# A change to a kernel

A Trainium2 kernel in Tile for eight cores. Each change is traced through the code before it is run; then its result is given, and at the end why.

## The inputs

From the reference program:

~~~python
kernel_name = 'mk_rec_standalone_d1_rec_9f20fc'
def setup_float32(seed: int = 0):
    np.random.seed(seed)
    _w = jnp.asarray
    def _rec_inputs():
        import jax
        import jax.numpy as jnp
        _rk = jax.random.key(0)
        r_sparse_embedding = -9.29491e-06 + 0.100016 * jax.random.normal(jax.random.fold_in(_rk, 1), (1024, 39, 64), jnp.float32)
        return r_sparse_embedding
    r_sparse_embedding = _rec_inputs()
    def _L0_rec_setup():
        import jax, jax.numpy as jnp
        import numpy as np
        B, F, E = (2048, 39, 64)
        HID = [64, 64, 64]
        def _cin_layer(Xk, X0, W, b):
            O = W.shape[0]
            Hk, Fdim = (Xk.shape[1], X0.shape[1])
            Wr = W.reshape(O, Hk, Fdim)
            return jnp.einsum('bhe,bfe,ohf->boe', Xk, X0, Wr) + b[None, :, None]
        key = jax.random.key(0)
        ks = jax.random.split(key, 10)
        x = jax.random.normal(ks[0], (B, F, E), dtype=jnp.float32) * 0.1
        in0, in12 = (F * F, F * HID[0])
        W0 = jax.random.normal(ks[1], (HID[0], in0), dtype=jnp.float32) * 0.02
        b0 = jnp.zeros((HID[0],), dtype=jnp.float32)
        W1 = jax.random.normal(ks[2], (HID[1], in12), dtype=jnp.float32) * 0.02
        b1 = jnp.zeros((HID[1],), dtype=jnp.float32)
        W2 = jax.random.normal(ks[3], (HID[2], in12), dtype=jnp.float32) * 0.02
        b2 = jnp.zeros((HID[2],), dtype=jnp.float32)
        fc_w = jax.random.normal(ks[4], (1, sum(HID)), dtype=jnp.float32) * 0.05
        fc_b = jnp.zeros((1,), dtype=jnp.float32)
        return {'sparse_embedding': x, 'W0': W0, 'b0': b0, 'W1': W1, 'b1': b1, 'W2': W2, 'b2': b2, 'fc_w': fc_w, 'fc_b': fc_b}
    _L0_rec_all = _L0_rec_setup()
    _L0_rec_in = {k: v for k, v in _L0_rec_all.items() if k in ('W0', 'b0', 'W1', 'b1', 'W2', 'b2', 'fc_w', 'fc_b', )}
    del _L0_rec_all
    return {
        "r_sparse_embedding": r_sparse_embedding,
        "L0_rec_W0": _L0_rec_in["W0"],
        "L0_rec_b0": _L0_rec_in["b0"],
        "L0_rec_W1": _L0_rec_in["W1"],
        "L0_rec_b1": _L0_rec_in["b1"],
        "L0_rec_W2": _L0_rec_in["W2"],
        "L0_rec_b2": _L0_rec_in["b2"],
        "L0_rec_fc_w": _L0_rec_in["fc_w"],
        "L0_rec_fc_b": _L0_rec_in["fc_b"],
    }
def setup_inputs():
    return {k: jnp.asarray(v).astype(jnp.bfloat16) for k, v in setup_float32(0).items()}
~~~

## The kernel

This version passes the check below.

~~~python
import concourse.bass as bass
from concourse import mybir
from concourse.masks import make_identity
BF = mybir.dt.bfloat16
F32 = mybir.dt.float32
MUL = mybir.AluOpType.mult
ADD = mybir.AluOpType.add
AF = mybir.ActivationFunctionType
AX = mybir.AxisListType
F, E, H = 39, 64, 64
NB = 128
N = NB * E
CH = [1024, 1024, 2048, 2048, 2048]
C0 = [sum(CH[:i]) for i in range(len(CH))]
SUB = [(c, o, min(1024, w)) for c, w in enumerate(CH) for o in range(0, w, 1024)]
NS = len(SUB)
SH = [(0, 0, 0), (22, 28, 34), (7, 16, 25), (3, 18, 33)]
PAIRS = [(0, 1), (1, 2), (0, 2), (0, 3), (1, 3), (2, 3)]
ONES = float.fromhex("0x1.007f00p+0")
R3 = 3 * F
XR = 73
def pack_runs(i, k):
    pos = []
    for j in range(3):
        d, a = (SH[k][j] - SH[i][j]) % F, SH[i][j]
        if d > 19:
            d, a = F - d, SH[k][j]
        pos.append((d, a))
    (d0, a0), (d1, a1), (d2, a2) = pos
    if d1 - d0 == d2 - d1 and a1 - a0 == a2 - a1:
        return [(0, 3, d0, a0, d1 - d0, a1 - a0)]
    if (d1 - d0) * 77 + a1 - a0 >= 0:
        return [(0, 2, d0, a0, d1 - d0, a1 - a0), (2, 1, d2, a2, 0, 0)]
    return [(0, 1, d0, a0, 0, 0), (1, 2, d1, a1, d2 - d1, a2 - a1)]
def input_shard_spec():
    return {"r_sparse_embedding": (("core_a", "core_b", "hbm"), None, None)}
def kernel(tc, ins, outs):
    nc = tc.nc
    x = ins["r_sparse_embedding"]
    W0, W1, W2 = ins["L0_rec_W0"], ins["L0_rec_W1"], ins["L0_rec_W2"]
    b0, b1, b2 = ins["L0_rec_b0"], ins["L0_rec_b1"], ins["L0_rec_b2"]
    fcw_d, fcb_d = ins["L0_rec_fc_w"], ins["L0_rec_fc_b"]
    out = outs[0]
    xv = x.rearrange("b f e -> f b e")
    xds = [nc.dram_tensor(f"xd{c}", [2 * F if c > 1 else XR, w], BF) for c, w in enumerate(CH)]
    def xrows(c, dims, first):
        w = CH[c]
        return bass.AP(tensor=xds[c][:].tensor, offset=first * w, ap=[[s * w, n] for s, n in dims] + [[1, w]])
    with (
        tc.sbuf_pool(name="const", bufs=1) as cp,
        tc.sbuf_pool(name="res", bufs=1) as rp,
        tc.sbuf_pool(name="work", bufs=3) as wp,
        tc.sbuf_pool(name="prods", bufs=4) as qp_,
        tc.psum_pool(name="ps", bufs=7) as pp,
        tc.psum_pool(name="pf", bufs=1) as pf,
        tc.manual_schedule(),
    ):
        V, G, A, SP = nc.vector, nc.gpsimd, nc.scalar, nc.sync
        T = [rp.tile([128, 4, w], BF, name=f"T{c}") for c, w in enumerate(CH)]
        Y = rp.tile([115, N // 2], BF, name="Y")
        PQ = cp.tile([NB, 12, E], BF, name="PQ")
        pd = nc.dram_tensor("pd", [12, N], BF)
        def ones(eng, ap):
            eng.memset(ap.bitcast(F32), ONES)
        def xcols(c):
            return xv[:, C0[c] // E : (C0[c] + CH[c]) // E, :]
        def x_xd(c):
            for r, n in ((0, F), (F, XR - F)):
                SP.dma_start(out=xds[c][r : r + n, :].rearrange("f (b e) -> f b e", e=E), in_=xcols(c)[0:n])
        def x_T(c):
            SP.dma_start(out=T[c][0:F, 0, :].rearrange("f (b e) -> f b e", e=E), in_=xcols(c))
        def T_xd(c, lo=0, hi=2048):
            src = T[c][0:F, 0, lo:hi]
            w, n = CH[c], hi - lo
            SP.dma_start(
                out=bass.AP(tensor=xds[c][:].tensor, offset=lo, ap=[[w, F], [F * w, 2], [1, n]]),
                in_=bass.AP(tensor=src.tensor, offset=src.offset, ap=[[src.ap[0][0], F], [0, 2], [1, n]]),
            )
        def xd_T(c, i, lo, hi):
            w = CH[c]
            def src(dims, first):
                return bass.AP(
                    tensor=xds[c][:].tensor, offset=first * w + lo, ap=[[k * w, n] for k, n in dims] + [[1, hi - lo]]
                )
            if i == 4:
                SP.dma_start(out=T[c][R3:128, 0:3, lo:hi], in_=src([(1, 11), (13, 3)], 0))
            elif i == 0 and c > 1:
                SP.dma_start(out=T[c][F:R3, 0, lo:hi], in_=src([(0, 2), (1, F)], 0))
            else:
                q = SH[i]
                SP.dma_start(out=T[c][0:R3, i, lo:hi], in_=src([(q[1] - q[0], 3), (1, F)], q[0]))
        def x_PQ(h):
            b = slice(64 * h, 64 * h + 64)
            SP.dma_start(
                out=PQ[b, 0:6, :].rearrange("b (i k) e -> b i (k e)", k=2),
                in_=bass.AP(
                    tensor=x[:, :, :].tensor, offset=(64 * h * F + 11) * E, ap=[[F * E, 64], [13 * E, 3], [1, 2 * E]]
                ),
            )
        def prod_pq(h):
            s = slice(64 * h, 64 * h + 64)
            for lo, hi, b in ((0, 4, 2), (4, 6, 0)):
                G.tensor_tensor(PQ[s, 6 + lo : 6 + hi, :], PQ[s, lo:hi, :], PQ[s, b : b + hi - lo, :], MUL)
        def PQ_pd(k, n=1):
            SP.dma_start(
                out=pd[:, 2048 * k : 2048 * (k + n)].rearrange("r (b e) -> b r e", e=E), in_=PQ[32 * k : 32 * (k + n)]
            )
        def pd_Y(k, n=1, eng=SP):
            for p in range(2):
                src = pd[:, 2048 * k : 2048 * (k + n)].rearrange("r (k p n) -> p r k n", p=2, n=1024)[p]
                r = 64 * p + F
                eng.dma_start(
                    out=Y[r : r + 12, 1024 * k : 1024 * (k + n)].rearrange("r (k n) -> r k n", n=1024), in_=src
                )
        w0f = cp.tile([H, F * F], BF, name="w0f")
        w2f = cp.tile([128, H * F // 2], BF, name="w2f")
        w1f = cp.tile([H, H * F], BF, name="w1f")
        fcw = cp.tile([128, 3], BF, name="fcw")
        bv = cp.tile([128, 3], BF, name="bv")
        fcb = cp.tile([1, 1], BF, name="fcb")
        warm_in = cp.tile([128, 512], BF, name="warm_in")
        V.memset(warm_in[:], 0.0)
        warm_ps = pp.tile([128, 512], F32, name="warm_ps", tag="a")
        def spin(n, cols=512):
            for _ in range(n):
                nc.tensor.matmul(warm_ps[:, 0:cols], lhsT=warm_in[:, 0:128], rhs=warm_in[:, 0:cols], start=True, stop=True)
        spin(9)
        x_xd(0)
        SP.dma_start(out=w0f[:], in_=W0[:, :])
        SP.dma_start(
            out=w2f[:], in_=bass.AP(tensor=W2[:, :].tensor, offset=0, ap=[[H * F // 2, 2], [H * F, H], [1, H * F // 2]])
        )
        SP.dma_start(out=w1f[:], in_=W1[:, :])
        for h in range(2):
            G.dma_start(
                out=fcw[H * h : H * h + H, :], in_=fcw_d[:, :].rearrange("a (l o) -> o (a l)", o=H),
                allow_slow_non_contiguous=True,
            )
        G.dma_start(out=bv[:, 0:1], in_=bass.AP(tensor=b0[:].tensor, offset=0, ap=[[0, 2], [1, H], [1, 1]]))
        G.dma_start(out=bv[0:H, 1:2], in_=b1[:].unsqueeze(1))
        G.dma_start(out=bv[0:H, 2:3], in_=b2[:].unsqueeze(1))
        G.dma_start(out=fcb[:], in_=fcb_d[:].unsqueeze(1))
        warm = cp.tile([1, 2], F32, name="warm")
        V.memset(warm[:], 1.0)
        A.activation(warm[0:1, 0:1], warm[0:1, 1:2], AF.Square)
        ident = cp.tile([128, 128], BF, name="ident")
        PWq = cp.tile([H, 7, 128], BF, name="PWq")
        PWr = cp.tile([H, 7, 128], BF, name="PWr")
        Z = cp.tile([128, 95], BF, name="Z")
        V.memset(Z[:], 0.0)
        V.memset(PWq[:, 3:7, :], 0.0)
        V.memset(PWr[:, 6, :], 0.0)
        ones(V, T[0][96:128, 3, :])
        sel = cp.tile([128, 2], BF, name="sel")
        V.memset(sel[:], 0.0)
        V.memset(sel[0:64, 0:1], 1.0)
        V.memset(sel[64:128, 1:2], 1.0)
        self_ = cp.tile([128, 2], F32, name="self_")
        V.tensor_copy(self_[:], sel[:])
        VV = cp.tile([H, R3], BF, name="VV")
        V.memset(VV[:], 0.0)
        khl = cp.tile([1, 2, 128], BF, name="khl")
        one64 = cp.tile([1, 64], BF, name="one64")
        V.memset(khl[:], 0.0)
        V.memset(one64[:], 1.0)
        make_identity(nc, ident[:])
        ones(V, T[1][96:128, 3, :])
        rest = [T[c][96:128, 3, o : o + 1024] for c in range(2, len(CH)) for o in range(0, CH[c], 1024)]
        for a in rest[:3]:
            ones(G, a)
        xd_T(0, 0, 0, 1024)
        xd_T(0, 4, 0, 1024)
        xd_T(0, 1, 0, 1024)
        xd_T(0, 2, 0, 1024)
        x_xd(1)
        x_T(2)
        xd_T(0, 3, 0, 1024)
        x_PQ(0)
        xd_T(1, 0, 0, 1024)
        xd_T(1, 4, 0, 1024)
        T_xd(2, 0, 1024)
        xd_T(1, 1, 0, 1024)
        xd_T(1, 2, 0, 1024)
        T_xd(2, 1024, 2048)
        xd_T(1, 3, 0, 1024)
        xd_T(2, 0, 0, 1024)
        xd_T(2, 4, 0, 1024)
        xd_T(2, 1, 0, 1024)
        xd_T(2, 2, 0, 1024)
        w1t = cp.tile([H, F, H], BF, name="w1t")
        w1v = w1f[:].rearrange("h (k f) -> h f k", f=F)
        G.tensor_copy(w1t[:, 24:39, :], w1v[:, 24:39, :])
        def make_D(S, D, cpy):
            st, pitch, o0 = S[:].tensor, S[:].ap[0][0], S[:].offset
            V.tensor_tensor(
                D[:, :, 0:39],
                bass.AP(tensor=st, offset=o0 + 1, ap=[[pitch, H], [1, 19], [60, 39]]),
                bass.AP(tensor=st, offset=o0 + 59, ap=[[pitch, H], [59, 19], [60, 39]]),
                ADD,
            )
            cpy(D[:, :, 39:77], D[:, :, 0:38])
        def pack(S, D, PW, lin, engs):
            st, pitch, o0 = S[:].tensor, S[:].ap[0][0], S[:].offset
            dt, dp, d0 = D[:].tensor, D[:].ap[0][0], D[:].offset
            wt, wp_, w6 = PW[:].tensor, PW[:].ap[0][0], PW[:].offset + 6 * 128
            def twice(col, step, dims, src, first, sdims):
                return (
                    bass.AP(tensor=wt, offset=w6 + col, ap=[[wp_, H], [step, 2]] + dims),
                    bass.AP(tensor=src.tensor, offset=src.offset + first, ap=[src.ap[0], [0, 2]] + sdims),
                )
            def tiles(ts):
                return [
                    (
                        PW[:, t, F * j : F * (j + n)].rearrange("h (j f) -> h j f", f=F),
                        bass.AP(tensor=dt, offset=d0 + (d - 1) * 77 + a, ap=[[dp, H], [sd * 77 + sa, n], [1, F]]),
                    )
                    for t in ts
                    for j, n, d, a, sd, sa in pack_runs(*PAIRS[t])
                ]
            c13 = d0 + 12 * 77
            groups = [tiles(range(3)), tiles(range(3, 6))]
            groups[0].append((PW[:, 0:3, R3:128], bass.AP(tensor=dt, offset=c13, ap=[[dp, H], [13, 3], [1, 11]])))
            groups[1].append(twice(45, 64, [[2, 3], [1, 2]], D[:], 12 * 77 + 11, [[13, 3], [1, 2]]))
            groups[1].append(twice(0, 64, [[1, F]], S[:], 0, [[60, F]]))
            if lin:
                ln = o0 + 58
                groups[1].append(
                    (PW[:, 3:6, R3:128], bass.AP(tensor=st, offset=ln, ap=[[pitch, H], [13 * 59, 3], [59, 11]]))
                )
                groups[1].append(twice(39, 64, [[2, 3], [1, 2]], S[:], 58 + 11 * 59, [[13 * 59, 3], [59, 2]]))
            for cps in groups:
                for n, (o, i) in enumerate(cps):
                    e = engs[n % len(engs)]
                    (e.copy if e is A else e.tensor_copy)(o, i)
                yield
        def transpose_w(PW, L, name, cpy):
            ps = pw[name]
            for t in range(7):
                nc.tensor.transpose(ps[:, t, :], PW[:, t, :], ident[0:H, 0:H])
            cpy(L[:], ps[:])
        pw = {}
        Lq = cp.tile([128, 7, H], BF, name="Lq")
        Lr = cp.tile([128, 7, H], BF, name="Lr")
        Dq = cp.tile([H, 19, 77], BF, name="Dq")
        Dr = cp.tile([H, 19, 77], BF, name="Dr")
        Sq = cp.tile([H, 58, 59], BF, name="Sq")
        Sr = cp.tile([H, 58, 59], BF, name="Sr")
        w0v = w0f[:].rearrange("o (f g) -> o f g", g=F)
        V.tensor_copy(Z[0:H, 31:32], fcw[0:H, 2:3])
        V.tensor_copy(Z[H:128, 63:64], fcw[H:128, 2:3])
        Vx = cp.tile([H, 59], BF, name="Vx")
        V.tensor_copy(Vx[:, 58:59], fcw[0:H, 1:2])
        bias = cp.tile([128, 2], F32, name="bias")
        V.tensor_copy(bias[:, 1:2], fcw[:, 0:1])
        A.copy(Sq[:, 0:39, 39:58], w0v[:, :, 0:19])
        V.tensor_copy(Sq[:, 0:39, 0:39], w0v)
        V.tensor_copy(bias[:, 0:1], bv[:, 0:1])
        V.tensor_copy(Sq[:, 39:58, 0:39], Sq[:, 0:19, 0:39])
        vp = pp.tile([H, F], F32, name="vp", tag="a")
        for h in range(H // 2):
            nc.tensor.matmul(
                vp[:], lhsT=Z[:, 31 - h : 95 - h], rhs=w2f[:, F * h : F * h + F], start=h == 0, stop=h == H // 2 - 1
            )
        A.copy(Vx[:, 0:39], vp[:])
        A.copy(Vx[:, 39:58], vp[:, 0:19])
        A.copy(w1t[:, 8:24, :], w1v[:, 8:24, :])
        make_D(Sq, Dq, V.tensor_copy)
        V.tensor_copy(
            bass.AP(tensor=VV[:].tensor, offset=VV[:].offset, ap=[VV[:].ap[0], [78, 2], [1, F]]),
            bass.AP(tensor=Vx[:].tensor, offset=Vx[:].offset, ap=[Vx[:].ap[0], [0, 2], [1, F]]),
        )
        list(pack(Sq, Dq, PWq, False, [V]))
        P, ps, sb = {}, {}, {}
        fy = pf.tile([128, 64 + NB], F32, name="fy")
        fin, yp = fy[:, 0:64], fy[0:1, 64 : 64 + NB]
        cvec = cp.tile([R3, 1], BF, name="cvec")
        kst = cp.tile([1, 1], F32, name="kst")
        nc.tensor.matmul(fin, lhsT=warm_in[:, 0:128], rhs=warm_in[:, 0:64], start=True, stop=False)
        def order(s):
            return (0, 1, 2, 3, 4, 5) if s in (1, 2, 3, 4, 5) else (1, 2, 0, 3, 4, 5)
        def vec(s, ts=None):
            ts = ts or order(s)
            c, o, w = SUB[s]
            if s not in P:
                P[s] = qp_.tile([128, 6, 1024], BF, name="P")
            for n in ts:
                i, k = PAIRS[n]
                e = G if n == {0: 0, 6: 5}.get(s) else V
                cuts = [(e, 0, w)]
                if s < 6 and n == 5 or s in (1, 2) and n == 2:
                    cuts = [(G, 0, w // 2), (V, w // 2, w)]
                for e, a, z in cuts:
                    e.tensor_tensor(P[s][:, n, a:z], T[c][:, i, o + a : o + z], T[c][:, k, o + a : o + z], MUL)
        def squares(s):
            c, o, w = SUB[s]
            r = 64 * (s % 2)
            A.activation(Y[r : r + F, s // 2 * 1024 : s // 2 * 1024 + w], T[c][0:F, 0, o : o + w], AF.Square)
        started = set()
        def bank(nm, s):
            if (nm, s) not in ps:
                ps[nm, s] = pp.tile([128, 512], F32, name="m" + nm, tag="a")
            return ps[nm, s]
        def mm(s, nm, ts=None, last=False):
            c, o, w = SUB[s]
            hw = w // 2
            L = Lq if nm == "q" else Lr
            p = bank(nm, s)
            for n in ts or order(s):
                st = (nm, s) not in started
                started.add((nm, s))
                for hf in range(2):
                    nc.tensor.matmul(
                        p[64 * hf : 64 * hf + 64, 0:hw], lhsT=L[:, n, :], rhs=P[s][:, n, hf * hw : hf * hw + hw],
                        start=st, stop=last and n == 5,
                    )
        def mm2(s, last=False):
            for n in order(s):
                mm(s, "q", [n], last)
                mm(s, "r", [n], last)
        def half_passes(k, rparts=None):
            for nm, L in (("q", Lq), ("r", Lr)):
                for s in (2 * k, 2 * k + 1):
                    hw, st = 512, ("q", s) not in started if nm == "q" else ("r", s) not in started
                    started.add((nm, s))
                    rows = slice(64 * (s % 2), 64 * (s % 2) + 51)
                    parts = rparts if rparts and s % 2 and nm == "r" else [(bank(nm, s), 0, hw)]
                    for p, a, n in parts:
                        for hf in range(2):
                            y = 1024 * k + hf * hw + a
                            nc.tensor.matmul(
                                p[64 * hf : 64 * hf + 64, 0:n], lhsT=L[rows, 6, :], rhs=Y[rows, y : y + n],
                                start=st, stop=not st,
                            )
        def linear(s):
            c, o, w = SUB[s]
            for k in range(w // 128):
                b = (C0[c] + o) // 128 + k
                a = o + 128 * k
                nc.tensor.matmul(fin[:, b : b + 1], lhsT=T[c][0:R3, 0, a : a + 128], rhs=cvec[:], start=False, stop=False)
        def evac(s, nm):
            hw = SUB[s][2] // 2
            sb[nm, s] = wp.tile([128, 512], BF, name="s" + nm)
            k = 0 if nm == "q" else 1
            A.activation(sb[nm, s][:, 0:hw], ps[nm, s][:, 0:hw], AF.Identity, bias=bias[:, k : k + 1])
        def prod(s, eng):
            hw = SUB[s][2] // 2
            sb["p", s] = qp_.tile([128, 512], BF, name="pr")
            eng.tensor_tensor(sb["p", s][:, 0:hw], sb["q", s][:, 0:hw], sb["r", s][:, 0:hw], MUL)
        def finish(s, p=None, ks=None, m=128):
            c, o, w = SUB[s]
            p = p or sb["p", s]
            for k in ks or range(w // 256):
                b = (C0[c] + o) // 128 + k
                for r in range(0, 128, m):
                    nc.tensor.matmul(
                        fin[r : r + m, b : b + w // 256 + 1 : w // 256],
                        lhsT=p[:, 128 * k + r : 128 * k + r + m], rhs=sel[:], start=False, stop=False,
                    )
        def qmm(g):
            n = min(8, F - 8 * g)
            qp = pp.tile([H, 8, 59], F32, name=f"qp{g}", tag="a")
            for i in range(n):
                nc.tensor.matmul(qp[:, i, :], lhsT=w1t[:, 8 * g + i, :] if g else w1v[:, i, :], rhs=Vx[:], start=True, stop=True)
            (V.tensor_copy if g == 2 else A.copy)(Sr[:, 8 * g : 8 * g + n, :], qp[:, 0:n, :])
        for nm in "qr":
            pw[nm] = pp.tile([128, 7, H], BF, name="pw" + nm, tag="a")
        cb = pp.tile([R3, 2], F32, name="cb", tag="a")
        qmm(0)
        qmm(1)
        G.tensor_copy(Sr[:, 39:55, 0:39], Sr[:, 0:16, 0:39])
        qmm(2)
        nc.tensor.matmul(cb[:, 0:1], lhsT=VV[:], rhs=bv[0:H, 1:2], start=True, stop=True)
        nc.tensor.matmul(cb[0:1, 1:2], lhsT=bv[0:H, 1:2], rhs=fcw[0:H, 1:2], start=True, stop=False)
        nc.tensor.matmul(cb[0:1, 1:2], lhsT=bv[0:H, 2:3], rhs=fcw[0:H, 2:3], start=False, stop=True)
        G.tensor_copy(Sr[:, 55:58, 0:39], Sr[:, 16:19, 0:39])
        qmm(3)
        qmm(4)
        transpose_w(PWq, Lq, "q", A.copy)
        squares(0)
        vec(0, [0, 1])
        make_D(Sr, Dr, V.tensor_copy)
        list(pack(Sr, Dr, PWr, True, [V, A]))
        vec(0, [2, 3, 4, 5])
        spin(2)
        mm(0, "q", [1])
        spin(3)
        for t in range(7):
            nc.tensor.transpose(pw["r"][:, t, :], PWr[:, t, :], ident[0:H, 0:H])
        for lo, hi in ((0, 3), (3, 7)):
            A.copy(Lr[:, lo:hi, :], pw["r"][:, lo:hi, :])
        mm(0, "q", [0])
        mm(0, "r", [1, 0])
        for n in (2, 3, 4, 5):
            mm(0, "q", [n])
            mm(0, "r", [n])
        squares(1)
        fcbf = cp.tile([1, 1], F32, name="fcbf")
        G.tensor_copy(fcbf[:], fcb[:])
        prod_pq(0)
        vec(1)
        PQ_pd(0, 2)
        xd_T(2, 3, 0, 1024)
        x_T(3)
        xd_T(2, 4, 1024, 2048)
        xd_T(2, 0, 1024, 2048)
        xd_T(2, 1, 1024, 2048)
        pd_Y(0, 2)
        xd_T(2, 2, 1024, 2048)
        T_xd(3, 0, 1024)
        xd_T(2, 3, 1024, 2048)
        x_T(4)
        T_xd(3, 1024, 2048)
        x_PQ(1)
        xd_T(3, 4, 0, 1024)
        mm2(1)
        A.copy(cvec[:], cb[:, 0:1])
        vec(2)
        V.tensor_tensor(cvec[64:R3, :], cb[64:R3, 0:1], cvec[64:R3, :], mybir.AluOpType.subtract)
        A.activation(kst[:], cb[0:1, 1:2], AF.Identity, bias=fcbf[0:1, 0:1], scale=float(E))
        V.tensor_copy(khl[:, 0, 0:128:64], kst[:].to_broadcast([1, 2]))
        V.tensor_tensor(khl[:, 1, 0:128:64], kst[:].to_broadcast([1, 2]), khl[:, 0, 0:128:64], mybir.AluOpType.subtract)
        squares(2)
        for a in rest[3:]:
            ones(G, a)
        vec(3)
        squares(3)
        prod_pq(1)
        xd_T(3, 1, 0, 1024)
        for i in (0, 2):
            xd_T(3, i, 0, 1024)
        T_xd(4, 0, 1024)
        xd_T(3, 3, 0, 1024)
        xd_T(3, 4, 1024, 2048)
        for i in (0, 1, 2):
            xd_T(3, i, 1024, 2048)
        xd_T(3, 3, 1024, 2048)
        PQ_pd(2, 2)
        T_xd(4, 1024, 2048)
        xd_T(4, 4, 0, 1024)
        xd_T(4, 1, 0, 1024)
        xd_T(4, 2, 0, 1024)
        pd_Y(2, 2)
        xd_T(4, 0, 0, 1024)
        xd_T(4, 3, 0, 1024)
        xd_T(4, 4, 1024, 2048)
        for i in (1, 2, 0, 3):
            xd_T(4, i, 1024, 2048)
        mm2(2)
        for i in range(2):
            nc.tensor.matmul(fin, lhsT=khl[:, i, :], rhs=one64[:], start=False, stop=False)
        linear(0)
        linear(1)
        half_passes(0)
        mm(3, "q", [0, 1])
        mm(3, "r", [0, 1])
        for n in (2, 3, 4, 5):
            mm(3, "q", [n])
            mm(3, "r", [n])
        for s in (0, 1):
            evac(s, "q")
            evac(s, "r")
        prod(0, G)
        vec(4)
        half_passes(1)
        linear(2)
        linear(3)
        squares(4)
        for s in (2, 3):
            evac(s, "q")
            evac(s, "r")
        prod(1, G)
        prod(2, G)
        vec(5)
        squares(5)
        prod(3, G)
        mm2(4)
        vec(6)
        squares(6)
        mm2(5)
        linear(4)
        linear(5)
        for k in range(4):
            finish(k)
        half_passes(2)
        for s in (4, 5):
            evac(s, "q")
            evac(s, "r")
        squares(7)
        vec(7)
        prod(4, G)
        prod(5, G)
        mm2(6)
        s = 7
        parts = [(0, 256), (256, 128), (384, 64), (448, 64)]
        bank("q", s)
        rs = [pp.tile([128, 512], F32, name="mr", tag="a") for _ in parts]
        half_passes(3, [(rs[h], a, n) for h, (a, n) in enumerate(parts)])
        linear(6)
        linear(7)
        finish(4)
        evac(6, "q")
        evac(6, "r")
        prod(6, G)
        c, o, w = SUB[s]
        def mm_part(h):
            a, n_ = parts[h]
            for n in order(s):
                for hf in range(2):
                    nc.tensor.matmul(
                        rs[h][64 * hf : 64 * hf + 64, 0:n_], lhsT=Lr[:, n, :],
                        rhs=P[s][:, n, hf * 512 + a : hf * 512 + a + n_], start=False, stop=n == 5,
                    )
        b0_ = (C0[c] + o) // E
        pr = cp.tile([128, 512], BF, name="pr7")
        mm(7, "q", last=True)
        evac(7, "q")
        fs2 = cp.tile([128, 4, 2], BF, name="fs2")
        def pr_part(h, acc=None):
            a, n = parts[h]
            V.scalar_tensor_tensor(
                pr[:, a : a + n], rs[h][:, 0:n], bias[:, 1:2], sb["q", s][:, a : a + n], ADD, MUL, accum_out=acc
            )
        acc = cp.tile([128, 2], BF, name="acc")
        finish(5, m=64)
        mm_part(0)
        pr_part(0)
        mm_part(1)
        pr_part(1)
        mm_part(2)
        pr_part(2, acc[:, 0:1])
        mm_part(3)
        pr_part(3, acc[:, 1:2])
        finish(6, m=64)
        nc.tensor.matmul(fin, lhsT=warm_in[:, 0:128], rhs=warm_in[:, 0:64], start=False, stop=True)
        fs = cp.tile([128, 64], BF, name="fs")
        A.copy(fs[:], fin)
        f2 = bank("q", 8)
        for k in range(3):
            for m in (0, 64):
                nc.tensor.matmul(
                    f2[m : m + 64, 2 * k : 2 * k + 2], lhsT=pr[:, 128 * k + m : 128 * k + m + 64], rhs=sel[:], start=True, stop=True
                )
        A.copy(fs2[:, 0:3, :], f2[:, 0:6].rearrange("p (k h) -> p k h", h=2))
        for m in range(2):
            nc.tensor.matmul(yp[:, m:NB:2], lhsT=sel[:, m : m + 1], rhs=fs[:], start=m == 0, stop=False)
        for m in range(2):
            nc.tensor.matmul(
                yp[:, b0_ : b0_ + 16].rearrange("o (h k m) -> o k h m", h=2, m=2)[:, 0:3, :, m],
                lhsT=sel[:, m : m + 1], rhs=fs2[:, 0:3, :], start=False, stop=False,
            )
        for h in range(2):
            nc.tensor.matmul(
                yp[:, b0_ + 8 * h + 6 : b0_ + 8 * h + 8], lhsT=sel[:, h : h + 1], rhs=acc[:], start=False, stop=h == 1
            )
        mine = cp.tile([1, NB], BF, name="mine")
        A.copy(mine[:], yp)
        every = cp.tile([1, 8, NB], BF, name="every")
        with tc.collective(replica_groups=[list(range(8))], shared_outs=[every[:]], sems=1) as cc:
            (recv,) = cc.sems
            cc.remote_dma_broadcast_einops(every[:], mine[:], remote_sem=recv, repeat="R p f -> S p R f")
            cc.wait_inc(recv, 16, acquire=[every[:]])
        SP.dma_start(out=out[:, :].rearrange("(r b) o -> o r b", r=8), in_=every[:])
~~~

## The check

Each version is built for the chip and then run in the instruction-level simulator with its race detector on. The run must end, and the outputs must be finite and agree with the reference within bounds. A version can fail by a data race, a semaphore race, a deadlock, NaN or inf, wrong values, a read of memory that it has not written, or a refusal by the build. The simulator fills memory that was never written with NaN and refuses most reads of bytes that still belong to an earlier tile. Tile gives a tile its slot at its first write; tiles of one tag take their slots in the order in which the code first writes them, while other ready work may be reordered; a deadlock over slots is found when the kernel is built. The race detector takes semaphore waits and drains, with what follows from them, as order. Queue order serves between TensorE's matmuls and transposes, except in the row-tile case below; on another engine it does not order a compute instruction's write after an earlier compute instruction's read, whatever the distance. It also counts as data races, when nothing orders them, two engines on one PSUM bank and 32-partition quadrant, reads included; two matmuls from different row tiles of one tiling mode into one bank and quadrant; and two Pool instructions in which different Q7 cores both read or both write the same 16 partitions, the cores being counted from each operand's start partition. A wait on an engine's compute instruction covers its earlier compute instructions. Most reads of SBUF or PSUM bytes last written under another tensor's name are refused, padding included.

## Change 1, to the kernel above

~~~diff
--- before.py
+++ after.py
@@ -14,11 +14,11 @@
 C0 = [sum(CH[:i]) for i in range(len(CH))]
 SUB = [(c, o, min(1024, w)) for c, w in enumerate(CH) for o in range(0, w, 1024)]
 NS = len(SUB)
-SH = [(0, 0, 0), (22, 28, 34), (7, 16, 25), (3, 18, 33)]
+SH = [(0, 4, 8), (11, 18, 25), (21, 13, 5), (23, 12, 1)]
 PAIRS = [(0, 1), (1, 2), (0, 2), (0, 3), (1, 3), (2, 3)]
 ONES = float.fromhex("0x1.007f00p+0")
 R3 = 3 * F
-XR = 73
+XR = 64
 def pack_runs(i, k):
     pos = []
     for j in range(3):
@@ -85,7 +85,7 @@
             if i == 4:
                 SP.dma_start(out=T[c][R3:128, 0:3, lo:hi], in_=src([(1, 11), (13, 3)], 0))
             elif i == 0 and c > 1:
-                SP.dma_start(out=T[c][F:R3, 0, lo:hi], in_=src([(0, 2), (1, F)], 0))
+                SP.dma_start(out=T[c][F:R3, 0, lo:hi], in_=src([(SH[0][1], 2), (1, F)], SH[0][1]))
             else:
                 q = SH[i]
                 SP.dma_start(out=T[c][0:R3, i, lo:hi], in_=src([(q[1] - q[0], 3), (1, F)], q[0]))
@@ -267,7 +267,7 @@
         make_D(Sq, Dq, V.tensor_copy)
         V.tensor_copy(
             bass.AP(tensor=VV[:].tensor, offset=VV[:].offset, ap=[VV[:].ap[0], [78, 2], [1, F]]),
-            bass.AP(tensor=Vx[:].tensor, offset=Vx[:].offset, ap=[Vx[:].ap[0], [0, 2], [1, F]]),
+            bass.AP(tensor=Vx[:].tensor, offset=Vx[:].offset, ap=[Vx[:].ap[0], [SH[0][2], 2], [1, F]]),
         )
         list(pack(Sq, Dq, PWq, False, [V]))
         P, ps, sb = {}, {}, {}
~~~

### Trace

1. Hunks in order.
   - `SH`: new shift table. It feeds `xd_T`, `pack_runs` and the two later hunks.
   - `XR` 73 to 64: row count of DRAM `xd0` and `xd1`, and of the second DMA in `x_xd`.
   - `xd_T`, `i == 0 and c > 1`: source becomes `[(4, 2), (1, 39)]` from row 4. It writes T[2..4] rows 39 to 116, slot 0.
   - `VV` copy: source step 0 becomes 8, reading `Vx`.
   - No semaphore, tag or PSUM tile is altered.

2. Do the six pairs still cover every difference once? Folded modulo 39:
   - (0,1): 11, 14, 17
   - (1,2): 10, 5, 19
   - (0,2): 18, 9, 3
   - (0,3): 16, 8, 7
   - (1,3): 12, 6, 15
   - (2,3): 2, 1, 4

   That is 1 to 19 without 13, each once. The old table also left out 13. Difference 13 comes from rows 117 to 127 (x[0:11], x[13:24], x[26:37]) and from `PQ`, none of which uses `SH`. The coverage is complete.

3. Does `pack_runs` name matching weights? `D[:, d-1, a+f]` holds W[f+a, f+a+d] plus its mirror.
   - (0,1): (11,0),(14,4),(17,8), one run of step 3·77+4 = 235.
   - (1,2): (10,11),(5,13),(19,25). First step -385+2 < 0, so the runs are 1 and 2, the latter of step 14·77+12.
   - (0,2): (18,21),(9,4),(3,5), last run of step -461.
   - (0,3): (16,23),(8,4),(7,1), last run of step -80.
   - (1,3): (12,11),(6,12),(15,25), last run of step 705.
   - (2,3): (2,21),(1,12),(4,1), last run of step 220.

   Sample: pair (1,2), j=2 multiplies x[f+25] by x[f+5]; 5+39-25 = 19, base 25. This agrees. The largest a+38 is 63, under 77, and d-1 reaches 18 of 19 rows.

4. Are negative engine steps new? Under the old table pair (0,1) gave (17,22),(11,28),(5,34), step -6·77+6 = -456, in the same expression on V. The new reads stay inside `D`: (0,2) goes from 8·77+4 down to 2·77+5. They step a free dimension, with dim 0 still `[dp, H]`, so the partition rule of the Trainium skill's SBUF page is kept.

5. Is `xd0`/`xd1` at 64 rows enough?
   - i=0: starts 0, 4, 8, last row 46.
   - i=1: 11, 18, 25, last row 63.
   - i=2: 21, 13, 5, last row 59.
   - i=3: 23, 12, 1, last row 61.
   - i=4: last row 36.

   The largest, 63, is exactly the last row. `x_xd` writes 0 to 38 and then 39 to 63 from `xcols(c)[0:25]`, so row 39+r is x[r]. All rows are written; the two DMAs precede the loads in the code. The allocated 78 rows for c > 1 cover everything, and `T_xd` fills both copies for its column range before `xd_T` reads that range.

6. Source `[[k*w, n]...]` now has k = -8 for i=2 and -11 for i=3. Is that legal? Addresses run 21w, 13w, 5w and 23w, 12w, 1w, all inside the tensor. The negative step is on DRAM, the innermost run remains contiguous, and the destination is the unchanged 117 partitions. The Trainium skill does not say that a DMA source needs ascending steps. Whether the builder's DMA path accepts them is not shown; the SBUF reads of step 4 prove the pattern class itself. A residual risk remains here.

7. Slot 0 for c > 1: `x_T` puts shift 0 in rows 0 to 38; the altered DMA puts row starts 4 and 8 in rows 39 to 116. This matches (0,4,8). For c = 0, 1 the general branch gives step 4 from row 0, the same content.

8. Who else reads slot 0? `squares` and `T_xd` read only `[0:F, 0]`, shift 0. `linear` reads `T[c][0:R3, 0]` against `cvec`. `VV` block 0 holds Vx[0:39], block 1 is zero by memset, and block 2 now takes Vx[8:47]. Rows 78 to 116 hold x[f+8], and Vx[39:58] repeats vp[0:19], so Vx[f+8] is the right wrapped coefficient. The residual `cvec[64:R3]` stays zero on 64 to 77 and holds the low part on 78 onward. High and low parts therefore multiply equal features.

9. Is Vx[39:47] ready? `A.copy(Vx[:, 39:58], vp[:, 0:19])` stands before the `VV` copy, and Tile derives the RAW wait from the overlapping access. Reads by a step of 8 overlap each other, which is harmless in a source.

10. The extra pack copies shift the V/A alternation for `PWr`. Outputs are disjoint columns: in tiles 0 to 5, 39j blocks below 117, then 117 to 127. The transposes read afterwards, under tracked dependencies. `ones` rows 96 to 116 of slot 3 are still overwritten by `xd_T` i=3.

11. Weighing: coverage, weights, rows and linear term agree throughout. The riskiest access is the descending DRAM source for i=2 and 3, closed for bounds by starts 5 and 1 with `XR = 64`. The forecast is a pass, with a small chance of a refusal over the negative step.

Verdict before the run: it passes the check (chance of passing: 83 in 100).

### Result

The version was refused by the build.

~~~text
ValueError: I-184: neuron-cc cannot compile the DMA traced at kernel.py:116. Its source access pattern on xd0 is [[-8192, 3], [1024, 39], [1, 1024]] ([step, count] in elements, after Bass reshaped it to match the other side), starting at element 21504. Dim 0 has a step of -8192, and only a later dim may step backwards through DRAM. Issue one DMA for each step of dim 0, or copy in forward order and reorder afterwards (a matmul with a flipped identity reverses the partitions of finite values).
~~~

## Trying a fix

The message refuses a DMA whose source on `xd0` has -8192 as its dim 0 step, starting at element 21504. With `w` = 1024 these are row step -8 and row 21: `xd_T(0, 2, 0, 1024)`, which takes `q[1] - q[0]` = 13 - 21 from the new `SH` row `(21, 13, 5)`. Step 6 of the trace left this risk open. Every old row of `SH` had a step of zero or more. The row `(23, 12, 1)` has the same slip, with step -11, and both recur for every `c`. Reordering the columns of `SH` cannot cure it, since slot 1 ascends where slots 2 and 3 descend. The repair must keep the shifts and avoid a backward dim 0, so a descending slot is loaded by one DMA for each block of 39 rows.

~~~diff
--- before.py
+++ after.py
@@ -89,5 +89,9 @@
             else:
                 q = SH[i]
-                SP.dma_start(out=T[c][0:R3, i, lo:hi], in_=src([(q[1] - q[0], 3), (1, F)], q[0]))
+                if q[1] < q[0]:
+                    for j in range(3):
+                        SP.dma_start(out=T[c][F * j : F * (j + 1), i, lo:hi], in_=src([(1, F)], q[j]))
+                else:
+                    SP.dma_start(out=T[c][0:R3, i, lo:hi], in_=src([(q[1] - q[0], 3), (1, F)], q[0]))
         def x_PQ(h):
             b = slice(64 * h, 64 * h + 64)
~~~

Slots 2 and 3 now read 39 ascending rows per DMA, from rows 21, 13, 5 and 23, 12, 1, into the same three partition blocks. No source dim steps backwards, and contents and bounds are unchanged. The added DMAs write disjoint rows and Tile gives each its own waits; only the slot 3 blocks that touch partitions 96 to 116 meet the earlier `ones`. A remaining risk is a refusal of another changed pattern that this first error hid. Chance of passing: 85 in 100.

The patched version passed the check.

The run confirms that splitting the descending slots cures the fault for the check: the patched version, not run on a chip, builds and agrees with the reference. The new shifts and the 64 rows of `xd0` and `xd1` stay. It gives up the single load of 117 rows for slots 2 and 3, each now three DMAs. The 64 rows, the slot 0 load and the `VV` step passed together; no run tested one alone.

## Why change 1 failed

The rule that decides comes from the build's message: neuron-cc cannot compile a DMA whose DRAM access pattern steps backwards in dim 0, and only a later dim may do so.

The same `src` line stands in the passing kernel, where the old table protected it: its slots have row steps 0, 6, 9 and 15, none of them negative.

On a chip. The build refuses this version, so no program exists and nothing reaches a chip.

The trace in hindsight. Step 6 went wrong. It computed the steps -8 and -11 and asked the right question, then wrote that "the SBUF reads of step 4 prove the pattern class itself". Those reads are operands of compute engines in SBUF, whose negative step sits behind the partition dim `[dp, H]`. They say nothing of a DMA source in DRAM whose negative step is dim 0.

The code showed the difference: `src` puts `[k * w, n]` first, and no `src` call of the passing kernel has a descending step. That made it a new form with no precedent, to be weighed heavily. Step 11 called the access closed "for bounds", which answers another question than legality. The patched version keeps the same rows and bounds and passes, so the form of the access was what had to change.

Step 3 also miscounts once: pair (1,3) has a last-run step of 9·77 + 13 = 706, not 705. The slip does not touch the result. Steps 2, 5 and 8, on coverage, rows and the linear term, hold.

To carry over. When a table of offsets feeds a DMA access pattern, compute the sign of dim 0's step on the DRAM side for every row: neuron-cc refuses a backward step there, and a negative later step in an engine's SBUF operand is no evidence for it.
